# A change to a kernel

A Trainium2 kernel in Tile for eight cores. Each change is traced through the code before it is run; then its result is given, and at the end why.

## The inputs

From the reference program:

~~~python
kernel_name = 'mk_seq_preln_d1_jaxref_r8_52768e'
~~~

The reference program's inputs, by name, type and shape, before any split over the cores:

~~~text
L0_attn_x: bfloat16 [2, 1024, 128]
L0_attn_Wq: bfloat16 [128, 128]
L0_attn_bq: bfloat16 [128]
L0_attn_Wk: bfloat16 [128, 128]
L0_attn_bk: bfloat16 [128]
L0_attn_Wv: bfloat16 [128, 128]
L0_attn_bv: bfloat16 [128]
L0_attn_Wp: bfloat16 [128, 128]
L0_attn_bp: bfloat16 [128]
L0_attn_rel_bias_table: bfloat16 [32, 16]
L0_ffn_Wr: bfloat16 [128, 8]
L0_ffn_norm_w: bfloat16 [8, 128]
L0_ffn_Wg: bfloat16 [8, 128, 256]
L0_ffn_Wu: bfloat16 [8, 128, 256]
L0_ffn_Wd: bfloat16 [8, 256, 128]
L0_ffn_f_norm: bfloat16 [128]
L0_ffn_fWg: bfloat16 [128, 64]
L0_ffn_fWu: bfloat16 [128, 64]
L0_ffn_fWd: bfloat16 [64, 128]
~~~

## The kernel

This version passes the check below. Parts that the changes do not touch are left out, as marked.

~~~python
import math
import ml_dtypes
import numpy as np
import concourse.bass as bass
from concourse import mybir
from concourse.kernels.custom_comms.mesh import tile_mesh_einops_device
F32 = mybir.dt.float32
FR = mybir.dt.float32r
BF = mybir.dt.bfloat16
AF = mybir.ActivationFunctionType
OP = mybir.AluOpType
GROUPS = [list(range(8))]
SCALE = 1.0 / math.sqrt(8.0)
NEAR = 240
EPS2 = 1e-11 / (1 + 1e-6)
QK2_MAX = (66.0 / SCALE) ** 2
TABLE_MAX = 6.0 / (2 * SCALE)
def input_shard_spec():
    cols = ("core_b", "hbm")
    return {
        "L0_attn_x": ("core_a", None, None),
        "L0_attn_Wq": (None, cols),
        "L0_attn_Wk": (None, cols),
        "L0_attn_Wv": (None, cols),
        "L0_attn_bq": (cols,),
        "L0_attn_bk": (cols,),
        "L0_attn_rel_bias_table": (None, cols),
    }
def _bucket(n):
    n = np.maximum(n, 0)
    ns = np.maximum(n, 1).astype(np.float32)
    big = 16 + (np.log(ns / np.float32(16)) / np.float32(math.log(8.0)) * np.float32(16)).astype(np.int32)
    return np.where(n < 16, n, np.minimum(big, 31))
# ... lines 34 to 42 left out
    eye = np.eye(128, dtype=np.float32)
# ... lines 44 to 60 left out
def kernel(tc, ins, outs):
    with tc.manual_schedule():
        _body(tc, ins, outs)
def _body(tc, ins, outs):
# ... lines 65 to 72 left out
    scr = nc.dram_tensor("toep", [4, 128 + NEAR], BF, kind="Internal")
    scr2 = nc.dram_tensor("toep_full", [4, 2047], BF, kind="Internal")
    A = lambda n: ins["L0_attn_" + n]
    M = lambda n: ins["L0_ffn_" + n]
    x = A("x")
    out = outs[0]
    V, S, G, T = nc.vector, nc.scalar, nc.gpsimd, nc.tensor
    AX = mybir.AxisListType.X
# ... lines 81 to 88 left out
    ):
        xn_ = [wk.tile([128, 4, 128], BF, name=f"x{v}") for v in range(2)]
        xsrc = lambda v: x[0, 512 * v:512 * v + 512, :].rearrange("(j p) c -> p j c", p=128)
        ident = cp.tile([128, 128], BF, name="ident")
        w = cp.tile([128, 96], BF, name="w")
        taug = cp.tile([33, 4], BF, name="taug")
        t31 = cp.tile([1, 4], BF, name="t31")
        oh = cp.tile([33, 128 + NEAR], BF, name="oh")
        bqk = cp.tile([128, 64], BF, name="bqk")
        cs = cp.tile([128, 8, 16], F32, name="cs")
        c2 = cp.tile([128, 768], BF, name="c2")
        rev_t = cp.tile([128, 128], BF, name="rev_t")
# ... lines 101 to 110 left out
        G.dma_start(out=taug[0:32, :], in_=A("rel_bias_table")[:, :])
        nc.sync.dma_start(out=cs[:], in_=c_cs[:, :, :])
        G.dma_start(out=t31[:], in_=A("rel_bias_table")[31:32, :])
# ... lines 114 to 116 left out
        avg = cp.tile([128, 128], BF, name="avg")
        V.memset(avg[:], 1.0 / 128)
        warm = cp.tile([1, 1], F32, name="warm")
        V.memset(warm[:], 0.0)
        S.preload_act_table_set("natural_log_exp_and_others")
        S.activation(out=warm[:], in_=warm[:], func=AF.Exp)
        ones = cp.tile([1, 128], BF, name="ones")
        V.memset(ones[:], 1.0)
        mones = cp.tile([1, 128], BF, name="mones")
        V.memset(mones[:], -1.0)
        Qn = wk.tile([128, 8, 4, 32], BF, name="Qn")
        Kn = wk.tile([128, 8, 4, 32], BF, name="Kn")
        V.memset(Qn[:].rearrange("p j a c -> p (j a) c")[:, :, 24:32], 0.0)
        V.memset(Kn[:].rearrange("p j a c -> p (j a) c")[:, :, 24:32], 0.0)
        Vx = cp.tile([128, 8, 4, 36], FR, name="Vx")
        pwe3 = cp.tile([128, 3], F32, name="pwe3")
# ... lines 133 to 136 left out
        G.memset(bass.AP(tensor=v0.tensor, offset=v0.offset + 32, ap=[v0.ap[0], [144, 8], [37, 4]]), 1.0)
        vfr = Vx[:]
        wc = wk.tile([128, 96], F32, name="wc")
        whl = cp.tile([128, 2, 96], BF, name="whl")
        def centre():
            wm = pms.tile([128, 96], F32, name="wm", tag="ms")
            T.matmul(wm[:], lhsT=avg[:], rhs=w[:], start=True, stop=True)
            V.tensor_tensor(out=wc[:], in0=w[:], in1=wm[:], op=OP.subtract)
            V.tensor_copy(out=whl[:, 0, :], in_=wc[:])
            V.tensor_tensor(out=whl[:, 1, :], in0=wc[:], in1=whl[:, 0, :], op=OP.subtract)
        QT = cp.tile([128, 1024], BF, name="QT")
        KT = cp.tile([128, 1024], BF, name="KT")
        xT = wk.tile([128, 8, 128], BF, name="xT")
        L = [dict(), dict()]
        def ln_stats(v, js=range(4)):
            d = L[v]
            if "st" not in d:
                d["st"] = wk.tile([128, 4, 6], F32, name=f"st{v}")
            for j in js:
                V.bn_stats(out=d["st"][:, j, :], in_=xn_[v][:, j, :])
        def ln_rstd(v):
            d = L[v]
            st = d["st"]
            dm = wk.tile([128, 4], F32, name=f"dm{v}")
            sv = wk.tile([128, 4], F32, name=f"sv{v}")
            rs = wk.tile([128, 4], F32, name=f"rs{v}")
# ... lines 163 to 167 left out
            lv = wk.tile([128, 4], F32, name=f"lv{v}")
# ... lines 169 to 171 left out
        def ln_xT(v, eng):
            xps = psc.tile([128, 4, 128], BF, name=f"xps{v}", tag="sc")
            for j in range(4):
                T.transpose(out=xps[:, j, :], in_=xn_[v][:, j, :], identity=ident[:])
            if eng is S:
                S.copy(out=xT[:, 4 * v:4 * v + 4, :], in_=xps[:])
            else:
                V.tensor_copy(out=xT[:, 4 * v:4 * v + 4, :], in_=xps[:])
        def ln_proj(v):
            pj = (pms if v else psc).tile([128, 4, 128], F32, name=f"pj{v}", tag="ms" if v else "sc")
            pqk = pj[:].rearrange("p j c -> p (j c)")[:, 0:256].rearrange("p (j c) -> p j c", c=64)
            pv_ = pj[:].rearrange("p j c -> p (j c)")[:, 256:384].rearrange("p (j c) -> p j c", c=32)
            for j in range(4):
                for s_ in range(2):
                    T.matmul(pqk[:, j, :], lhsT=xT[:, 4 * v + j, :], rhs=whl[:, s_, 0:64], start=s_ == 0 and j == 0, stop=False)
                    T.matmul(pv_[:, j, :], lhsT=xT[:, 4 * v + j, :], rhs=whl[:, s_, 64:96], start=False, stop=s_ == 1 and j == 3)
            L[v]["pqk"], L[v]["pv"], L[v]["pj"] = pqk, pv_, pj
        def rope_bias(v, eng, eng0=None):
            J0 = 4 * v
            csv = cs[:, J0:J0 + 4, :]
            tb = lambda lo, hi: csv[:, :, lo:hi].unsqueeze(2).to_broadcast([128, 4, 8, hi - lo])
            bc = wk.tile([128, 4, 8, 8], F32, name=f"bc{v}")
            bt = wk.tile([128, 4, 8, 8], F32, name=f"bt{v}")
            bv_ = bqk[:].rearrange("p (h d) -> p h d", d=8).unsqueeze(1)
            (eng0 or eng).tensor_tensor(out=bc[:], in0=bv_.to_broadcast([128, 4, 8, 8]), in1=tb(0, 8), op=OP.mult)
            eng.tensor_tensor(out=bt[:, :, :, 0:4], in0=bv_[:, :, :, 4:8].to_broadcast([128, 4, 8, 4]), in1=tb(8, 12), op=OP.mult)
            eng.tensor_tensor(out=bt[:, :, :, 4:8], in0=bv_[:, :, :, 0:4].to_broadcast([128, 4, 8, 4]), in1=tb(12, 16), op=OP.mult)
            eng.tensor_tensor(out=bc[:], in0=bc[:], in1=bt[:], op=OP.add)
            L[v]["bc"] = bc
        def rope(v):
            d = L[v]
            pqk, rs = d["pqk"], d["rs"]
            csr = wk.tile([128, 4, 16], F32, name=f"csr{v}")
# ... lines 205 to 207 left out
            m1 = wk.tile([128, 4, 8, 8], F32, name=f"m1{v}")
            m2 = wk.tile([128, 4, 8, 8], F32, name=f"m2{v}")
# ... lines 210 to 214 left out
        def rope_end(v):
            d = L[v]
            m1 = d["m1"]
            rp = wk.tile([128, 2, 4, 32], F32, name=f"rp{v}")
            V.tensor_tensor(
                out=rp[:].rearrange("p q j c -> p j q c"),
                in0=m1[:].rearrange("p j (q a) d -> p j q (a d)", q=2),
                in1=d["bc"][:].rearrange("p j (q a) d -> p j q (a d)", q=2), op=OP.add)
            d["rp"] = rp
        def v_evac(v):
            V.tensor_tensor(
                out=bass.AP(tensor=vfr.tensor, offset=vfr.offset + 576 * v, ap=[vfr.ap[0], [144, 4], [44, 4], [1, 8]]),
                in0=L[v]["pv"].rearrange("p j (a d) -> p j a d", d=8),
                in1=L[v]["rs"][:].unsqueeze(2).unsqueeze(3).to_broadcast([128, 4, 4, 8]), op=OP.mult)
        def hilo(v, qc, kc, mid=None):
            J0 = 4 * v
            rp = L[v]["rp"]
# ... lines 232 to 242 left out
        def qkT0(mid):
            qps = psc.tile([128, 4, 128], BF, name="qps", tag="sc")
            kps = psc.tile([128, 4, 128], BF, name="kps", tag="sc")
            for j in range(4):
                T.transpose(out=qps[:, j, :], in_=Qn[:, j].rearrange("p a c -> p (a c)"), identity=ident[:])
            for j in range(4):
                T.transpose(out=kps[:, j, :], in_=Kn[:, j].rearrange("p a c -> p (a c)"), identity=ident[:])
            V.tensor_copy(out=QT[:, 0:512], in_=qps[:].rearrange("p j t -> p (j t)"))
            S.copy(out=KT[:, 0:512], in_=kps[:].rearrange("p j t -> p (j t)"))
            mid()
        qkb = []
        def qT1():
            both = pms.tile([128, 2, 4, 128], BF, name="qk_ps", tag="ms")
            qkb.append(both)
            for j in range(4):
                T.transpose(out=both[:, 0, j, :], in_=Qn[:, 4 + j].rearrange("p a c -> p (a c)"), identity=ident[:])
            V.tensor_copy(out=QT[:, 512:1024], in_=both[:, 0].rearrange("p j t -> p (j t)"))
        def kT1():
            both = qkb[0]
            for j in range(4):
                T.transpose(out=both[:, 1, j, :], in_=Kn[:, 4 + j].rearrange("p a c -> p (a c)"), identity=ident[:])
            V.tensor_copy(out=KT[:, 512:1024], in_=both[:, 1].rearrange("p j t -> p (j t)"))
        hank = wk.tile([128, 4, NEAR], BF, name="hank")
        EB = cp.tile([128, 4, NEAR], F32, name="EB")
        fsbt = []
        def toeplitz():
            fps = ppv.tile([4, 128 + NEAR], F32, name="fps", tag="pv")
            T.matmul(fps[:], lhsT=taug[:], rhs=oh[:], start=True, stop=True)
            fsb = wk.tile([4, 128 + NEAR], BF, name="fsb")
            fsbt.append(fsb)
            S.copy(out=fsb[:], in_=fps[:])
            nc.sync.dma_start(out=scr[:, :], in_=fsb[:])
            sa = scr[:, :]
            nc.sync.dma_start(out=hank[:], in_=bass.AP(tensor=sa.tensor, offset=0, ap=[[1, 128], [128 + NEAR, 4], [1, NEAR]]))
        epst = [None, None]
        def near_factor(h, step):
            if step == 0:
                eps_ = ppv.tile([128, 2, NEAR], F32, name=f"eps{h}", tag="pv")
                epst[h] = eps_
                T.matmul(eps_[:], lhsT=rev, rhs=hank[:, 2 * h:2 * h + 2, :], start=True, stop=False)
                T.matmul(eps_[:], lhsT=mones[:], rhs=t31[:, 2 * h:2 * h + 2].unsqueeze(2).to_broadcast([1, 2, NEAR]), start=False, stop=True)
            else:
                S.activation(out=EB[:, 2 * h:2 * h + 2, :], in_=epst[h][:], func=AF.Exp, scale=SCALE)
        def spin(n):
            d = psc.tile([128, 2, 512], F32, name=f"spin{len(spins)}", tag="sc")
            spins.append(d)
            for _ in range(n):
                T.matmul(d[:, 0, 0:128], lhsT=ident[:], rhs=ident[:], start=True, stop=True)
        def spin_pj(n):
            for _ in range(n):
                T.matmul(L[1]["pj"][:, 3, :], lhsT=ident[:], rhs=ident[:], start=True, stop=True)
        spins = []
        ln_stats(0)
        ln_rstd(0)
        ln_xT(0, S)
        toeplitz()
        spin(4)
        centre()
        spin(6)
        rope_bias(0, G, V)
        ln_stats(1, [0])
        ln_proj(0)
        ln_xT(1, S)
        spin(4)
        ln_proj(1)
        rope(0)
        rope_end(0)
        spin(10)
        hilo(0, S.copy, G.tensor_copy, mid=lambda: ln_stats(1, [1]))
        ln_stats(1, [2, 3])
        rope_bias(1, G)
        qkT0(lambda: ln_rstd(1))
        pid = nc.sync.partition_id()
        eye = cp.tile([128, 128], F32, name="eye")
        wp = cp.tile([128, 128], BF, name="wp")
        bvb = cp.tile([128, 1], BF, name="bvb")
        bpr = cp.tile([1, 128], BF, name="bpr")
        xs = wk.tile([128, 8, 32], BF, name="xs")
        nc.sync.dma_start(out=c2[:], in_=c_2[:, 128:896])
        nc.sync.dma_start(out=xs[:], in_=x[0, :, :].rearrange("(i p) c -> p i c", p=128)[:, :, bass.ds((pid % 4) * 32, 32)])
        nc.sync.dma_start(out=eye[:], in_=c_eye[:, :])
        nc.sync.dma_start(out=wp[:], in_=A("Wp")[:, :])
        nc.sync.dma_start(out=bvb[:], in_=A("bv")[:].unsqueeze(1))
        nc.sync.dma_start(out=bpr[:], in_=A("bp")[:].unsqueeze(0))
        wr_b = cp.tile([128, 8], BF, name="wr_b")
        nc.sync.dma_start(out=wr_b[:], in_=M("Wr")[:, :])
        nwt = cp.tile([128, 9], BF, name="nwt")
        nc.sync.dma_start(out=nwt[:, 0:8], in_=M("norm_w")[:, :].rearrange("e c -> c e"))
        nc.sync.dma_start(out=nwt[:, 8:9], in_=M("f_norm")[:].unsqueeze(1))
        wgu_r = wk.tile([128, 8, 2, 256], BF, name="wgu_r")
        fgu_r = wk.tile([128, 2, 64], BF, name="fgu_r")
        wd = cp.tile([128, 8, 2, 128], BF, name="wd")
        fwd = cp.tile([64, 128], BF, name="fwd")
        nc.sync.dma_start(out=wgu_r[:, :, 0, :], in_=M("Wg").rearrange("e c f -> c e f"))
        nc.sync.dma_start(out=wgu_r[:, :, 1, :], in_=M("Wu").rearrange("e c f -> c e f"))
        nc.sync.dma_start(out=fgu_r[:, 0, :], in_=M("fWg")[:, :])
        nc.sync.dma_start(out=fgu_r[:, 1, :], in_=M("fWu")[:, :])
        nc.sync.dma_start(out=wd[:], in_=M("Wd").rearrange("e (k p) h -> p e k h", p=128))
        nc.sync.dma_start(out=fwd[:], in_=M("fWd")[:, :])
        smask = cp.tile([128, 8], F32, name="smask")
        nc.sync.dma_start(out=smask[:], in_=c_sm[bass.ds(pid, 1), :].to_broadcast([128, 8]))
        wgu = cp.tile([128, 8, 2, 256], BF, name="wgu")
        fgu = cp.tile([128, 2, 64], BF, name="fgu")
        nwf = cp.tile([128, 9], F32, name="nwf")
        wr = cp.tile([128, 8], F32, name="wr")
        xrx = wk.tile([128, 8, 32], BF, name="xrx")
        ohb = wk.tile([128, 2, 8], BF, name="ohb")
        bvm = wk.tile([128, 128], BF, name="bvm")
        def x_exchange():
            tile_mesh_einops_device(tc, xrx[:], xs[:], rearrange="R (t S) i c -> S (i t) R c", replica_groups=GROUPS)
        def small_consts():
            G.tensor_copy(out=bvm[:], in_=bvb[:].to_broadcast([128, 128]))
            G.tensor_copy(out=wr[:], in_=wr_b[:])
            G.tensor_scalar(out=nwf[:], in0=nwt[:], scalar1=(1 + 1e-6) ** -0.5, scalar2=None, op0=OP.mult)
        def scale_w(e):
            V.tensor_scalar(out=wgu[:, e], in0=wgu_r[:, e], scalar1=nwf[:, e:e + 1], scalar2=None, op0=OP.mult)
            if e == 7:
                V.tensor_scalar(out=fgu[:], in0=fgu_r[:], scalar1=nwf[:, 8:9], scalar2=None, op0=OP.mult)
        pairs = []
        for v in range(2):
            c0 = 512 * v
            tl = []
            for J in range(4 + 4 * v):
                qs = max(128 * J, c0)
                it = (J, qs, c0 + 512 - qs, 256 if J == 3 + 4 * v else 0)
                if it[3]:
                    tl[-1].append(it)
                else:
                    tl.append([it])
            if v:
                tl = tl[4:] + tl[3::-1]
            for ti, items in enumerate(tl):
                pairs.append(dict(v=v, items=items, first=ti == 0, last=ti == len(tl) - 1, tot=items[-1][3] + items[-1][2],
                                  c0=c0, nm=f"{v}_{items[0][0]}", s=[None, None], P=[None, None]))
        pvt = [None, None]
        def scores(m):
            if m >= len(pairs):
                return
            d = pairs[m]
            for pr in range(2):
                d["s"][pr] = psc.tile([128, 2, 512], F32, name=f"s{d['nm']}_{pr}", tag="sc")
            nI = len(d["items"])
            for k, (J, qs, wdt, off) in enumerate(d["items"]):
                for a in range(4):
                    T.matmul(d["s"][a // 2][:, a % 2, off:off + wdt], lhsT=KT[32 * a:32 * a + 32, 128 * J:128 * J + 128],
                             rhs=QT[32 * a:32 * a + 32, qs:qs + wdt], start=k == 0, stop=k == nI - 1, tile_position=(32 * a, 0))
        def expo(m, pr):
            d = pairs[m]
            P = pp.tile([128, 2, 512], FR, name=f"P{d['nm']}_{pr}", tag="P")
            d["P"][pr] = P
            S.activation(out=P[:, :, 0:d["tot"]], in_=d["s"][pr][:, :, 0:d["tot"]], func=AF.Exp, scale=SCALE)
        def near(m, pr, eng):
            d = pairs[m]
            for (J, qs, wdt, off) in d["items"]:
                u0 = qs - 128 * J
                nw = min(NEAR - u0, wdt)
                if nw > 0:
                    sl = d["P"][pr][:, :, off:off + nw]
                    eng.tensor_tensor(out=sl, in0=sl.bitcast(F32), in1=EB[:, 2 * pr:2 * pr + 2, u0:u0 + nw], op=OP.mult)
        def pvmm(m, prs=(0, 1)):
            if m < 0:
                return
            d = pairs[m]
            if d["first"] and 0 in prs:
                pvt[d["v"]] = ppv.tile([36, 512], F32, name=f"pv{d['v']}", tag="pv")
            pv = pvt[d["v"]]
            c0 = d["c0"]
            for pr in prs:
                for k, (J, qs, wdt, off) in enumerate(d["items"]):
                    for i in range(2):
                        T.matmul(pv[:, qs - c0:qs - c0 + wdt], lhsT=Vx[:, J, 2 * pr + i, :], rhs=d["P"][pr][:, i, off:off + wdt],
                                 start=d["first"] and pr == 0 and i == 0 and k == 0, stop=d["last"] and pr == 1 and i == 1 and k == len(d["items"]) - 1)
        yrt = [None, None]
        ysbt = [None, None]
        def y_evac(v):
            pv = pvt[v]
            ysb = wk.tile([36, 512], F32, name=f"ysb{v}")
            ysbt[v] = ysb
            V.tensor_copy(out=ysb[:, 0:256], in_=pv[:, 0:256])
            if v:
                S.copy(out=ysb[:, 256:512], in_=pv[:, 256:512])
            else:
                V.tensor_copy(out=ysb[:, 256:512], in_=pv[:, 256:512])
        def y_out(v):
            ysb = ysbt[v]
            yt = pms.tile([128, 4, 36], F32, name=f"yt{v}", tag="ms")
            for i in range(4):
                T.transpose(out=yt[:, i, :], in_=ysb[:, 128 * i:128 * i + 128], identity=eye[0:36, 0:36])
            rec = wk.tile([128, 4, 4], F32, name=f"rec{v}")
            V.reciprocal(out=rec[:], in_=yt[:, :, 32:36])
            yn = wk.tile([128, 4, 32], F32, name=f"yn{v}")
            V.tensor_tensor(
                out=yn[:].rearrange("p i (a d) -> p i a d", d=8), in0=yt[:, :, 0:32].rearrange("p i (a d) -> p i a d", d=8),
                in1=rec[:].unsqueeze(3).to_broadcast([128, 4, 4, 8]), op=OP.mult)
            V.copy_predicated(out=yfb[v].rearrange("p i c -> p (i c)"), mask=ok[:].to_broadcast([128, 128]), data=yn[:].rearrange("p i c -> p (i c)"))
            yn = yfb[v]
            yr = wk.tile([64, 8, 32], F32, name=f"yr{v}")
            tile_mesh_einops_device(tc, yr[:], yn, rearrange="R (t S) i c -> S (i t) R c", replica_groups=GROUPS)
            yrt[v] = yr
        mx = wk.tile([128, 2, 2], F32, name="mx")
        m3 = wk.tile([128, 3], F32, name="m3")
        G.memset(m3[:], 0.0)
        ok = wk.tile([128, 1], mybir.dt.int32, name="ok")
        yfb_all = cp.tile([128, 8, 32], F32, name="yfb")
        yfb = [yfb_all[:, 4 * v:4 * v + 4, :] for v in range(2)]
        G.memset(yfb_all[:], 0.0)
        def guard_sq(v):
            sq = wk.tile([128, 256], F32, name=f"sq{v}")
            rpf = L[v]["rp"][:].rearrange("p q j c -> p (q j c)")
            G.tensor_tensor(out=sq[:], in0=rpf, in1=rpf, op=OP.mult)
            L[v]["sq"] = sq
        def guard_max(v):
            n2 = wk.tile([128, 32], F32, name=f"n2{v}")
            V.reduce_sum(out=n2[:], in_=L[v]["sq"][:].rearrange("p (n d) -> p n d", d=8), axis=AX)
            V.reduce_max(out=mx[:, v, :], in_=n2[:].rearrange("p (q n) -> p q n", q=2), axis=AX)
        def guard_all(step):
            if step == 0:
                V.tensor_tensor(out=m3[:, 0:2], in0=mx[:, 0, :], in1=mx[:, 1, :], op=OP.max)
                V.tensor_reduce(out=m3[0:32, 2:3], in_=taug[0:32, :], axis=AX, op=OP.max, apply_absolute_value=True)
                return
            mt = pms.tile([3, 128], F32, name="mt", tag="ms")
            T.transpose(out=mt[:], in_=m3[:], identity=eye[:])
            m1_ = wk.tile([3, 1], F32, name="m1_")
            V.reduce_max(out=m1_[:], in_=mt[:], axis=AX)
            L[0]["m1_"] = m1_
        def guard_flag(step):
            if step == 0:
                mb = pms.tile([128, 3], F32, name="mb", tag="ms")
                T.matmul(mb[:], lhsT=L[0]["m1_"][:].to_broadcast([3, 128]), rhs=eye[0:3, 0:3], start=True, stop=True)
                L[0]["mb"] = mb
                return
            mb = L[0]["mb"]
            fl = wk.tile([128, 4], F32, name="fl")
            V.tensor_copy(out=fl[:, 0:3], in_=mb[:])
            V.tensor_scalar(out=fl[:, 3:4], in0=fl[:, 0:1], scalar1=fl[:, 1:2], scalar2=QK2_MAX, op0=OP.mult, op1=OP.is_le)
            V.tensor_scalar(out=ok[:], in0=fl[:, 2:3], scalar1=TABLE_MAX, scalar2=fl[:, 3:4], op0=OP.is_le, op1=OP.mult)
        def exact_attention():
            fA = pms.tile([128, 512], F32, name="fA", tag="ms")
            fB = ppv.tile([128, 512], F32, name="fB", tag="pv")
            flag = nc.values_load(ok[0:1, 0:1], skip_runtime_bounds_check_because="only compared with 0")
            with tc.If(flag == 0):
                n0 = 1023 - 127
                frow = wk.tile([4, 2047], BF, name="frow")
                G.memset(frow[:, 0:n0], -1e30)
                V.tensor_copy(out=frow[:, n0:n0 + 128 + NEAR], in_=fsbt[0][:])
                V.tensor_copy(out=frow[:, n0 + 128 + NEAR:], in_=fsbt[0][:, 127 + NEAR:128 + NEAR].to_broadcast([4, 2047 - n0 - 128 - NEAR]))
                nc.sync.dma_start(out=scr2[:, :], in_=frow[:])
                BH = wk.tile([128, 4, 1920], BF, name="BH")
                sa = scr2[:, :]
                nc.sync.dma_start(out=BH[:], in_=bass.AP(tensor=sa.tensor, offset=0, ap=[[1, 128], [2047, 4], [1, 1920]]))
                m = wk.tile([128, 2], F32, name="fm")
                P = wk.tile([128, 1024], F32, name="fP")
                PT = wk.tile([128, 4, 128], FR, name="fPT")
                QB = wk.tile([128, 128], BF, name="QB")
                hm = wk.tile([128, 4], F32, name="hm")
                G.memset(hm[:], 0.0)
                for a in range(4):
                    G.memset(hm[32 * a:32 * a + 32, a:a + 1], 1.0)
                with tc.For_i(0, 8) as I:
                    for a in range(4):
                        V.tensor_scalar(out=QB[:], in0=QT[:, bass.ds(I * 128, 128)], scalar1=hm[:, a:a + 1], scalar2=None, op0=OP.mult)
                        for c in (0, 512):
                            r0, r1 = 1023 - c, 511 - c
                            T.matmul((fB if c else fA)[:], lhsT=QB[:], rhs=KT[:, r0:r1 if r1 >= 0 else None:-1], start=True, stop=False)
                            T.matmul((fB if c else fA)[:], lhsT=ident[:], rhs=BH[:, a, bass.ds(I * 128 + c, 512)], start=False, stop=True)
                        V.reduce_max(out=m[:, 0:1], in_=fA[:], axis=AX)
                        V.reduce_max(out=m[:, 1:2], in_=fB[:], axis=AX)
                        V.tensor_scalar(out=m[:, 1:2], in0=m[:, 0:1], scalar1=m[:, 1:2], scalar2=-SCALE, op0=OP.max, op1=OP.mult)
                        S.activation(out=P[:, 512:1024], in_=fA[:, ::-1], func=AF.Exp, scale=SCALE, bias=m[:, 1:2])
                        S.activation(out=P[:, 0:512], in_=fB[:, ::-1], func=AF.Exp, scale=SCALE, bias=m[:, 1:2])
                        for g in (0, 4):
                            for j in range(g, g + 4):
                                T.transpose(out=fA[:, 128 * (j - g):128 * (j - g) + 128], in_=P[:, 128 * j:128 * j + 128], identity=eye[:])
                            V.tensor_copy(out=PT[:].rearrange("p j q -> p (j q)"), in_=fA[:])
                            for j in range(g, g + 4):
                                T.matmul(fB[:, 0:36], lhsT=PT[:, j - g, :], rhs=Vx[:, j, a, :], start=j == 0, stop=j == 7)
                        V.reciprocal(out=m[:, 0:1], in_=fB[:, 32 + a:33 + a])
                        V.tensor_scalar(out=yfb_all[:].rearrange("p i c -> p (i c)")[:, bass.ds(I * 32 + 8 * a, 8)],
                                        in0=fB[:, 8 * a:8 * a + 8], scalar1=m[:, 0:1], scalar2=None, op0=OP.mult)
        R = [dict(), dict()]
        def route_units(v):
            d = R[v]
            def u0():
                yr = yrt[v]
                yz = pms.tile([128, 2, 128], F32, name=f"yz{v}", tag="ms")
                for b in range(2):
                    T.transpose(out=yz[:, 0, 64 * b:64 * b + 64], in_=yr[:, 4 * b:4 * b + 4, :].rearrange("p r c -> p (r c)"), identity=eye[0:64, 0:64])
                z = yz[:, 1, :]
                T.matmul(z, lhsT=bvm[:], rhs=wp[:], start=True, stop=False)
                T.matmul(z, lhsT=ones[:], rhs=bpr[:], start=False, stop=False)
                for b in range(2):
                    T.matmul(z, lhsT=sel(v, b), rhs=xrx[:, 4 * b:4 * b + 4, :].rearrange("p r c -> p (r c)"), start=False, stop=False)
                d["yp"], d["z"] = yz[:, 0, :], z
            def u1():
                yh = wk.tile([128, 128], BF, name=f"yh{v}")
                yl = wk.tile([128, 128], BF, name=f"yl{v}")
                if v:
                    S.copy(out=yh[:], in_=d["yp"])
                else:
                    V.tensor_copy(out=yh[:], in_=d["yp"])
                V.tensor_tensor(out=yl[:], in0=d["yp"], in1=yh[:], op=OP.subtract)
                d["yh"], d["yl"] = yh, yl
            def u2():
                T.matmul(d["z"], lhsT=d["yh"][:], rhs=wp[:], start=False, stop=False)
                T.matmul(d["z"], lhsT=d["yl"][:], rhs=wp[:], start=False, stop=True)
            def u3():
                x2 = wk.tile([128, 128], F32, name=f"x2_{v}")
                st = wk.tile([128, 6], F32, name=f"st2_{v}")
                mv = wk.tile([128, 2], F32, name=f"mv{v}")
                V.bn_stats(out=st[:], in_=d["z"])
                V.bn_aggr(out=mv[:], in_=st[:])
                pw = wk.tile([128, 3], F32, name=f"pw{v}")
                var = mv[:, 1:2]
                va = wk.tile([128, 3], F32, name=f"va{v}")
                V.tensor_scalar(out=va[:, 0:3:2], in0=var.to_broadcast([128, 2]), scalar1=EPS2, scalar2=None, op0=OP.add)
                G.tensor_tensor(out=pw[:, 0:1], in0=va[:, 0:1], in1=pwe3[:, 0:1], op=OP.pow)
                V.tensor_scalar(out=va[:, 1:2], in0=var, scalar1=1e-5, scalar2=None, op0=OP.add)
                G.tensor_tensor(out=pw[:, 1:3], in0=va[:, 1:3], in1=pwe3[:, 1:3], op=OP.pow)
                d.update(x2=x2, mv=mv, pw=pw)
            def u3x():
                S.copy(out=d["x2"][:], in_=d["z"])
            def u4():
                h = wk.tile([128, 128], F32, name=f"h{v}")
                V.tensor_scalar(out=h[:], in0=d["z"], scalar1=d["mv"][:, 0:1], scalar2=d["pw"][:, 0:1], op0=OP.subtract, op1=OP.mult)
                hp = pms.tile([128, 128], F32, name=f"hp{v}", tag="ms")
                T.transpose(out=hp[:], in_=h[:], identity=eye[:])
                d["hp"] = hp
            def u5():
                hTf = wk.tile([128, 128], F32, name=f"hTf{v}")
                hTb = wk.tile([128, 128], BF, name=f"hTb{v}")
                V.tensor_copy(out=hTb[:], in_=d["hp"][:])
                if v:
                    S.copy(out=hTf[:], in_=d["hp"][:])
                else:
                    V.tensor_copy(out=hTf[:], in_=d["hp"][:])
                d["hTb"], d["hTf"] = hTb, hTf
            def u6():
                lp = pms.tile([128, 8], F32, name=f"lp{v}", tag="ms")
                T.matmul(lp[:], lhsT=d["hTf"][:], rhs=wr[:], start=True, stop=True)
                d["lp"] = lp
            def u7():
                pw = d["pw"]
                lg = wk.tile([128, 8], F32, name=f"lg{v}")
                V.tensor_scalar(out=lg[:], in0=d["lp"][:], scalar1=pw[:, 1:2], scalar2=pw[:, 2:3], op0=OP.mult, op1=OP.mult)
                m8 = wk.tile([128, 8], F32, name=f"m8{v}")
                V.max(out=m8[:], in_=lg[:])
                lm = wk.tile([128, 8], F32, name=f"lm{v}")
                V.tensor_scalar(out=lm[:], in0=lg[:], scalar1=m8[:, 0:1], scalar2=None, op0=OP.subtract)
                ohf = wk.tile([128, 8], F32, name=f"ohf{v}")
                V.tensor_scalar(out=ohf[:], in0=lg[:], scalar1=m8[:, 1:2], scalar2=None, op0=OP.is_ge)
                V.tensor_copy(out=ohb[:, v, :], in_=ohf[:])
                d.update(lm=lm, ohf=ohf)
            def u7b():
                th = wk.tile([128, 8], F32, name=f"th{v}")
                S.activation(out=th[:], in_=d["lm"][:], func=AF.Tanh, scale=0.5)
                d["th"] = th
            def u8():
                xn = wk.tile([128, 128], F32, name=f"xn{v}")
                G.tensor_scalar(out=xn[:], in0=d["x2"][:], scalar1=d["mv"][:, 0:1], scalar2=d["pw"][:, 1:2], op0=OP.subtract, op1=OP.mult)
                base = wk.tile([128, 128], F32, name=f"base{v}")
                G.tensor_tensor(out=base[:], in0=d["x2"][:], in1=xn[:], op=OP.add)
                d.update(xn=xn, base=base)
            def u9():
                sm = wk.tile([128, 2], F32, name=f"sm{v}")
                ex = wk.tile([128, 8], F32, name=f"ex{v}")
                om = wk.tile([128, 8], F32, name=f"om{v}")
                V.tensor_scalar(out=om[:], in0=d["th"][:], scalar1=-1.0, scalar2=1.0, op0=OP.mult, op1=OP.add)
                V.reciprocal(out=om[:], in_=om[:])
                V.scalar_tensor_tensor(out=ex[:], in0=d["th"][:], scalar=1.0, in1=om[:], op0=OP.add, op1=OP.mult)
                d["ex"] = ex
                V.reduce_sum(out=sm[:, 0:1], in_=ex[:], axis=AX)
                V.reciprocal(out=sm[:, 1:2], in_=sm[:, 0:1])
                wt = wk.tile([128, 8], F32, name=f"wt{v}")
                V.scalar_tensor_tensor(out=wt[:], in0=d["ex"][:], scalar=sm[:, 1:2], in1=d["ohf"][:], op0=OP.mult, op1=OP.mult)
                sw = wk.tile([128, 1], F32, name=f"sw{v}")
                V.reduce_sum(out=sw[:], in_=wt[:], axis=AX)
                accp = wk.tile([128, 128], F32, name=f"accp{v}")
                G.tensor_scalar(out=accp[:], in0=d["xn"][:], scalar1=sw[:], scalar2=None, op0=OP.mult)
                acc = wk.tile([128, 128], F32, name=f"acc{v}")
                d.update(wt=wt, acc=acc, accp=accp)
            return [u0, u1, u2, u3, u4, u5, u6, u7, u8, u9, u3x, u7b]
        def e_up(v, g):
            d = R[v]
            if g == 4:
                gu = ppv.tile([128, 2, 256], F32, name=f"gu{v}_{g}", tag="pv")
                d["gu", g] = gu
                for k in range(2):
                    T.matmul(gu[0:64, 0, 128 * k:128 * k + 128], lhsT=fgu[:, k, :], rhs=d["hTb"][:], start=True, stop=True)
                return
            gu = psc.tile([128, 2, 512], F32, name=f"gu{v}_{g}", tag="sc")
            d["gu", g] = gu
            for k in range(2):
                for q in range(4):
                    e, f = 2 * g + q // 2, q % 2
                    T.matmul(gu[:, k, 128 * q:128 * q + 128], lhsT=wgu[:, e, k, 128 * f:128 * f + 128], rhs=d["hTb"][:], start=True, stop=True)
        def e_act(v, g):
            d = R[v]
            gu = d["gu", g]
            pr, wd_ = (64, 128) if g == 4 else (128, 512)
            ga = ap_.tile([pr, wd_], BF, name=f"ga{v}_{g}", tag="ga")
            S.activation(out=ga[:], in_=gu[0:pr, 0, 0:wd_], func=AF.Gelu)
            d["ga", g] = ga
        def e_mul(v, g):
            d = R[v]
            gu = d["gu", g]
            pr, wd_ = (64, 128) if g == 4 else (128, 512)
            at = ap_.tile([pr, wd_], BF, name=f"at{v}_{g}", tag="at")
            src = gu[0:64, 0, 128:256] if g == 4 else gu[:, 1, :]
            V.tensor_tensor(out=at[:], in0=d["ga", g][:], in1=src, op=OP.mult)
            d["at", g] = at
        def e_dn(v, g):
            d = R[v]
            at = d["at", g]
            if g == 4:
                T.matmul(d["gu", 4][:, 1, 0:128], lhsT=at[:], rhs=fwd[:], start=True, stop=True)
                return
            D = d["gu", g][:, 0, 0:256].rearrange("p (i c) -> p i c", i=2)
            d["D", g] = D
            for i in range(2):
                for f in range(2):
                    T.matmul(D[:, i, :], lhsT=at[:, 256 * i + 128 * f:256 * i + 128 * f + 128], rhs=wd[:, 2 * g + i, f, :], start=f == 0, stop=f == 1)
        def e_acc(v, g):
            d = R[v]
            if g == 4:
                fo = wk.tile([128, 128], F32, name=f"fo{v}")
                S.copy(out=fo[:], in_=d["gu", 4][:, 1, 0:128])
                d["fo"] = fo
                return
            acc, wt = d["acc"], d["wt"]
            if g == 3:
                V.tensor_tensor(out=acc[:], in0=acc[:], in1=d["accp"][:], op=OP.add)
            for i in range(2):
                e = 2 * g + i
                D = d["D", g][:, i, :]
                if i == 1 and g < 3:
                    t = ap_.tile([128, 128], F32, name=f"t{v}_{g}", tag="t")
                    S.activation(out=t[:], in_=D, func=AF.Copy, scale=wt[:, e:e + 1])
                    G.tensor_tensor(out=d["accp"][:], in0=d["accp"][:], in1=t[:], op=OP.add)
                elif e == 0:
                    V.tensor_scalar(out=acc[:], in0=D, scalar1=wt[:, e:e + 1], scalar2=None, op0=OP.mult)
                else:
                    V.scalar_tensor_tensor(out=acc[:], in0=D, scalar=wt[:, e:e + 1], in1=acc[:], op0=OP.mult, op1=OP.add)
        gat = wk.tile([128, 8, 16], BF, name="gat")
        def count_gather():
            tile_mesh_einops_device(tc, gat[:], ohb[:].rearrange("p v e -> p (v e)"), repeat="R p c -> S p R c", replica_groups=GROUPS)
        def positions():
            gs = wk.tile([128, 16], BF, name="gs")
            gl = wk.tile([128, 16], BF, name="gl")
            gmk = wk.tile([128, 8, 16], F32, name="gmk")
            with nc.allow_low_precision(reason="counts up to 8 are exact in bf16"):
                V.reduce_sum(out=gs[:], in_=gat[:].rearrange("p r c -> p c r"), axis=AX)
                G.tensor_tensor(out=gmk[:], in0=gat[:], in1=smask[:].unsqueeze(2).to_broadcast([128, 8, 16]), op=OP.mult)
                V.reduce_sum(out=gl[:], in_=gmk[:].rearrange("p r c -> p c r"), axis=AX)
            pos = pms.tile([128, 2, 8], F32, name="pos", tag="ms")
            for v in range(2):
                T.matmul(pos[:, v, :], lhsT=(lstr, a_le)[v], rhs=gs[:, 0:8], start=True, stop=False)
                T.matmul(pos[:, v, :], lhsT=(a_lt, lstr)[v], rhs=gs[:, 8:16], start=False, stop=False)
                T.matmul(pos[:, v, :], lhsT=ident[:], rhs=gl[:, 8 * v:8 * v + 8], start=False, stop=True)
            ov = wk.tile([128, 2, 2], F32, name="ov")
            dr = wk.tile([128, 2, 8], F32, name="dr")
            for v in range(2):
                V.scalar_tensor_tensor(out=dr[:, v, :], in0=pos[:, v, :], scalar=512.0, in1=R[v]["ohf"][:], op0=OP.is_ge, op1=OP.mult)
            V.reduce_max(out=ov[:, 0, :], in_=dr[:], axis=AX)
            V.tensor_scalar(out=ov[:, 1, :], in0=ov[:, 0, :], scalar1=-1.0, scalar2=1.0, op0=OP.mult, op1=OP.add)
            for v in range(2):
                R[v]["ov"], R[v]["nov"] = ov[:, 0, v:v + 1], ov[:, 1, v:v + 1]
        def fin_base(v):
            d = R[v]
            fb = wk.tile([128, 128], F32, name=f"fb{v}")
            G.tensor_scalar(out=fb[:], in0=d["fo"][:], scalar1=d["ov"], scalar2=None, op0=OP.mult)
            G.tensor_tensor(out=fb[:], in0=fb[:], in1=d["base"][:], op=OP.add)
            d["fb"] = fb
        def final(v):
            d = R[v]
            res = wk.tile([128, 128], BF, name=f"res{v}")
            V.scalar_tensor_tensor(out=res[:], in0=d["acc"][:], scalar=d["nov"], in1=d["fb"][:], op0=OP.mult, op1=OP.add)
            ev = wk.tile([128, 8, 128], BF, name=f"ev{v}")
            tile_mesh_einops_device(tc, ev[:], res[:], repeat="R p c -> S p R c", replica_groups=GROUPS)
            for b in range(2):
                nc.sync.dma_start(out=out[b, 512 * v:512 * v + 512, :].rearrange("(k r) c -> k r c", r=8), in_=ev[64 * b:64 * b + 64])
        r0, r1 = route_units(0), route_units(1)
        NP = len(pairs)
        spin(8)
        scores(0)
        expo(0, 0)
        x_exchange()
        rope(1)
        guard_sq(0)
        rope_end(1)
        near_factor(0, 0)
        expo(0, 1)
        scores(1)
        spin_pj(12)
        near_factor(0, 1)
        near_factor(1, 0)
        hilo(1, V.tensor_copy, G.tensor_copy)
        expo(1, 0)
        near_factor(1, 1)
        scores(2)
        qT1()
        guard_sq(1)
        guard_max(0)
        kT1()
        expo(1, 1)
        guard_max(1)
        small_consts()
        near(0, 0, V)
        near(0, 1, G)
        guard_all(0)
        near(1, 0, V)
        near(1, 1, G)
        expo(2, 0)
        scores(3)
        pvmm(0)
        guard_all(1)
        expo(2, 1)
        near(2, 0, V)
        near(2, 1, G)
        expo(3, 0)
        scores(4)
        pvmm(1)
        guard_flag(0)
        guard_flag(1)
        expo(3, 1)
        near(3, 0, V)
        near(3, 1, G)
        expo(4, 0)
        scores(5)
        pvmm(2)
        y_evac(0)
        exact_attention()
        expo(4, 1)
        near(4, 0, V)
        near(4, 1, G)
        expo(5, 0)
        scores(6)
        y_out(0)
        pvmm(3)
        expo(5, 1)
        near(5, 0, V)
        near(5, 1, G)
        scale_w(0)
        expo(6, 0)
        scores(7)
        pvmm(4)
        expo(6, 1)
        near(6, 0, V)
        near(6, 1, G)
        scale_w(1)
        expo(7, 0)
        scores(8)
        r0[0]()
        pvmm(5)
        r0[1]()
        scale_w(2)
        expo(7, 1)
        pvmm(6)
        scale_w(3)
        expo(8, 0)
        scores(9)
        r0[2]()
        r0[3]()
        pvmm(7)
        expo(8, 1)
        scale_w(4)
        scale_w(5)
        r0[4]()
        r0[5]()
        expo(9, 0)
        pvmm(8)
        expo(9, 1)
        scale_w(6)
        scale_w(7)
        r0[10]()
        pvmm(9)
        y_evac(1)
        S.preload_act_table_set("gelu_and_others")
        y_out(1)
        e_up(0, 0)
        r0[6]()
        r0[7]()
        e_act(0, 0)
        r0[11]()
        e_up(0, 1)
        e_mul(0, 0)
        e_act(0, 1)
        e_dn(0, 0)
        e_up(0, 4)
        e_act(0, 4)
        r0[8]()
        r0[9]()
        e_mul(0, 1)
        e_dn(0, 1)
        e_mul(0, 4)
        e_dn(0, 4)
        e_acc(0, 0)
        r1[0]()
        r1[1]()
        e_up(0, 2)
        r1[2]()
        e_act(0, 2)
        e_acc(0, 1)
        r1[3]()
        e_acc(0, 4)
        e_mul(0, 2)
        e_up(0, 3)
        e_dn(0, 2)
        e_act(0, 3)
        r1[10]()
        r1[4]()
        e_acc(0, 2)
        r1[5]()
        e_up(1, 0)
        e_act(1, 0)
        r1[6]()
        e_mul(0, 3)
        e_dn(0, 3)
        r1[7]()
        r1[11]()
        count_gather()
        e_up(1, 4)
        e_act(1, 4)
        e_mul(1, 0)
        e_up(1, 1)
        e_act(1, 1)
        e_dn(1, 0)
        r1[8]()
        r1[9]()
        e_acc(0, 3)
        e_acc(1, 0)
        e_mul(1, 4)
        e_dn(1, 4)
        e_up(1, 2)
        e_act(1, 2)
        e_mul(1, 1)
        e_dn(1, 1)
        e_acc(1, 4)
        e_acc(1, 1)
        e_up(1, 3)
        e_act(1, 3)
        e_mul(1, 2)
        e_dn(1, 2)
        positions()
        fin_base(0)
        fin_base(1)
        final(0)
        e_acc(1, 2)
        e_mul(1, 3)
        e_dn(1, 3)
        e_acc(1, 3)
        final(1)
~~~

## The check

Each version is built for the chip and then run in the instruction-level simulator with its race detector on. The run must end, and the outputs must be finite and agree with the reference within bounds. A version can fail by a data race, a semaphore race, a deadlock, NaN or inf, wrong values, a read of memory that it has not written, or a refusal by the build. The simulator fills memory that was never written with NaN and refuses most reads of bytes that still belong to an earlier tile. Tile gives a tile its slot at its first write; tiles of one tag take their slots in the order in which the code first writes them, while other ready work may be reordered; a deadlock over slots is found when the kernel is built.

## Change 1, to the kernel above

~~~diff
--- before.py
+++ after.py
@@ -524,7 +524,7 @@
             d = R[v]
             def u0():
                 yr = yrt[v]
-                yz = pms.tile([128, 2, 128], F32, name=f"yz{v}", tag="ms")
+                yz = pms.tile([128, 4, 128], F32, name=f"yz{v}", tag="ms")
                 for b in range(2):
                     T.transpose(out=yz[:, 0, 64 * b:64 * b + 64], in_=yr[:, 4 * b:4 * b + 4, :].rearrange("p r c -> p (r c)"), identity=eye[0:64, 0:64])
                 z = yz[:, 1, :]
@@ -532,7 +532,7 @@
                 T.matmul(z, lhsT=ones[:], rhs=bpr[:], start=False, stop=False)
                 for b in range(2):
                     T.matmul(z, lhsT=sel(v, b), rhs=xrx[:, 4 * b:4 * b + 4, :].rearrange("p r c -> p (r c)"), start=False, stop=False)
-                d["yp"], d["z"] = yz[:, 0, :], z
+                d["yp"], d["z"], d["yz"] = yz[:, 0, :], z, yz
             def u1():
                 yh = wk.tile([128, 128], BF, name=f"yh{v}")
                 yl = wk.tile([128, 128], BF, name=f"yl{v}")
@@ -559,40 +559,48 @@
                 V.tensor_scalar(out=va[:, 1:2], in0=var, scalar1=1e-5, scalar2=None, op0=OP.add)
                 G.tensor_tensor(out=pw[:, 1:3], in0=va[:, 1:3], in1=pwe3[:, 1:3], op=OP.pow)
                 d.update(x2=x2, mv=mv, pw=pw)
+            def spin_yz(n):
+                for _ in range(n):
+                    T.matmul(d["yz"][:, 3, :], lhsT=ident[:], rhs=ident[:], start=True, stop=True)
+            d["spin"] = spin_yz
             def u3x():
                 S.copy(out=d["x2"][:], in_=d["z"])
             def u4():
                 h = wk.tile([128, 128], F32, name=f"h{v}")
                 V.tensor_scalar(out=h[:], in0=d["z"], scalar1=d["mv"][:, 0:1], scalar2=d["pw"][:, 0:1], op0=OP.subtract, op1=OP.mult)
-                hp = pms.tile([128, 128], F32, name=f"hp{v}", tag="ms")
-                T.transpose(out=hp[:], in_=h[:], identity=eye[:])
-                d["hp"] = hp
+                d["hp"] = d["yz"][:, 2, :]
+                T.transpose(out=d["hp"], in_=h[:], identity=eye[:])
             def u5():
                 hTf = wk.tile([128, 128], F32, name=f"hTf{v}")
                 hTb = wk.tile([128, 128], BF, name=f"hTb{v}")
-                V.tensor_copy(out=hTb[:], in_=d["hp"][:])
+                V.tensor_copy(out=hTb[:], in_=d["hp"])
                 if v:
-                    S.copy(out=hTf[:], in_=d["hp"][:])
+                    S.copy(out=hTf[:], in_=d["hp"])
                 else:
-                    V.tensor_copy(out=hTf[:], in_=d["hp"][:])
+                    V.tensor_copy(out=hTf[:], in_=d["hp"])
                 d["hTb"], d["hTf"] = hTb, hTf
             def u6():
-                lp = pms.tile([128, 8], F32, name=f"lp{v}", tag="ms")
-                T.matmul(lp[:], lhsT=d["hTf"][:], rhs=wr[:], start=True, stop=True)
+                lp = d["yz"][:, 0, 0:8]
+                T.matmul(lp, lhsT=d["hTf"][:], rhs=wr[:], start=True, stop=True)
                 d["lp"] = lp
             def u7():
                 pw = d["pw"]
                 lg = wk.tile([128, 8], F32, name=f"lg{v}")
-                V.tensor_scalar(out=lg[:], in0=d["lp"][:], scalar1=pw[:, 1:2], scalar2=pw[:, 2:3], op0=OP.mult, op1=OP.mult)
+                V.tensor_scalar(out=lg[:], in0=d["lp"], scalar1=pw[:, 1:2], scalar2=pw[:, 2:3], op0=OP.mult, op1=OP.mult)
                 m8 = wk.tile([128, 8], F32, name=f"m8{v}")
                 V.max(out=m8[:], in_=lg[:])
                 lm = wk.tile([128, 8], F32, name=f"lm{v}")
                 V.tensor_scalar(out=lm[:], in0=lg[:], scalar1=m8[:, 0:1], scalar2=None, op0=OP.subtract)
                 ohf = wk.tile([128, 8], F32, name=f"ohf{v}")
                 V.tensor_scalar(out=ohf[:], in0=lg[:], scalar1=m8[:, 1:2], scalar2=None, op0=OP.is_ge)
+                d.update(lm=lm, ohf=ohf)
                 V.tensor_copy(out=ohb[:, v, :], in_=ohf[:])
-                d.update(lm=lm, ohf=ohf)
             def u7b():
+                if v == 0:
+                    ex = wk.tile([128, 8], F32, name="ex0")
+                    S.activation(out=ex[:], in_=d["lm"][:], func=AF.Exp)
+                    d["ex"] = ex
+                    return
                 th = wk.tile([128, 8], F32, name=f"th{v}")
                 S.activation(out=th[:], in_=d["lm"][:], func=AF.Tanh, scale=0.5)
                 d["th"] = th
@@ -604,23 +612,27 @@
                 d.update(xn=xn, base=base)
             def u9():
                 sm = wk.tile([128, 2], F32, name=f"sm{v}")
-                ex = wk.tile([128, 8], F32, name=f"ex{v}")
-                om = wk.tile([128, 8], F32, name=f"om{v}")
-                V.tensor_scalar(out=om[:], in0=d["th"][:], scalar1=-1.0, scalar2=1.0, op0=OP.mult, op1=OP.add)
-                V.reciprocal(out=om[:], in_=om[:])
-                V.scalar_tensor_tensor(out=ex[:], in0=d["th"][:], scalar=1.0, in1=om[:], op0=OP.add, op1=OP.mult)
-                d["ex"] = ex
+                if v:
+                    ex = wk.tile([128, 8], F32, name="ex1")
+                    om = wk.tile([128, 8], F32, name="om1")
+                    V.tensor_scalar(out=om[:], in0=d["th"][:], scalar1=-1.0, scalar2=1.0, op0=OP.mult, op1=OP.add)
+                    V.reciprocal(out=om[:], in_=om[:])
+                    V.scalar_tensor_tensor(out=ex[:], in0=d["th"][:], scalar=1.0, in1=om[:], op0=OP.add, op1=OP.mult)
+                    d["ex"] = ex
+                ex = d["ex"]
                 V.reduce_sum(out=sm[:, 0:1], in_=ex[:], axis=AX)
                 V.reciprocal(out=sm[:, 1:2], in_=sm[:, 0:1])
                 wt = wk.tile([128, 8], F32, name=f"wt{v}")
                 V.scalar_tensor_tensor(out=wt[:], in0=d["ex"][:], scalar=sm[:, 1:2], in1=d["ohf"][:], op0=OP.mult, op1=OP.mult)
                 sw = wk.tile([128, 1], F32, name=f"sw{v}")
                 V.reduce_sum(out=sw[:], in_=wt[:], axis=AX)
+                acc = wk.tile([128, 128], F32, name=f"acc{v}")
+                d.update(wt=wt, acc=acc, sw=sw)
+            def u9p():
                 accp = wk.tile([128, 128], F32, name=f"accp{v}")
-                G.tensor_scalar(out=accp[:], in0=d["xn"][:], scalar1=sw[:], scalar2=None, op0=OP.mult)
-                acc = wk.tile([128, 128], F32, name=f"acc{v}")
-                d.update(wt=wt, acc=acc, accp=accp)
-            return [u0, u1, u2, u3, u4, u5, u6, u7, u8, u9, u3x, u7b]
+                G.tensor_scalar(out=accp[:], in0=d["xn"][:], scalar1=d["sw"][:], scalar2=None, op0=OP.mult)
+                d["accp"] = accp
+            return [u0, u1, u2, u3, u4, u5, u6, u7, u8, u9, u3x, u7b, u9p]
         def e_up(v, g):
             d = R[v]
             if g == 4:
@@ -719,7 +731,7 @@
             ev = wk.tile([128, 8, 128], BF, name=f"ev{v}")
             tile_mesh_einops_device(tc, ev[:], res[:], repeat="R p c -> S p R c", replica_groups=GROUPS)
             for b in range(2):
-                nc.sync.dma_start(out=out[b, 512 * v:512 * v + 512, :].rearrange("(k r) c -> k r c", r=8), in_=ev[64 * b:64 * b + 64])
+                (nc.scalar if v and b else nc.sync).dma_start(out=out[b, 512 * v:512 * v + 512, :].rearrange("(k r) c -> k r c", r=8), in_=ev[64 * b:64 * b + 64])
         r0, r1 = route_units(0), route_units(1)
         NP = len(pairs)
         spin(8)
@@ -744,41 +756,44 @@
         guard_max(0)
         kT1()
         expo(1, 1)
-        guard_max(1)
-        small_consts()
         near(0, 0, V)
         near(0, 1, G)
+        guard_max(1)
         guard_all(0)
         near(1, 0, V)
         near(1, 1, G)
         expo(2, 0)
         scores(3)
-        pvmm(0)
-        guard_all(1)
+        pvmm(0, (0,))
         expo(2, 1)
         near(2, 0, V)
         near(2, 1, G)
+        small_consts()
         expo(3, 0)
         scores(4)
-        pvmm(1)
-        guard_flag(0)
-        guard_flag(1)
+        pvmm(0, (1,))
+        guard_all(1)
+        pvmm(1, (0,))
         expo(3, 1)
         near(3, 0, V)
         near(3, 1, G)
         expo(4, 0)
         scores(5)
-        pvmm(2)
-        y_evac(0)
-        exact_attention()
+        guard_flag(0)
+        guard_flag(1)
+        pvmm(1, (1,))
+        pvmm(2, (0,))
         expo(4, 1)
         near(4, 0, V)
         near(4, 1, G)
         expo(5, 0)
         scores(6)
+        pvmm(2, (1,))
+        y_evac(0)
+        expo(5, 1)
+        exact_attention()
         y_out(0)
         pvmm(3)
-        expo(5, 1)
         near(5, 0, V)
         near(5, 1, G)
         scale_w(0)
@@ -792,102 +807,105 @@
         expo(7, 0)
         scores(8)
         r0[0]()
+        r0[1]()
         pvmm(5)
-        r0[1]()
+        r0[2]()
+        r0[3]()
         scale_w(2)
         expo(7, 1)
         pvmm(6)
         scale_w(3)
         expo(8, 0)
         scores(9)
-        r0[2]()
-        r0[3]()
+        r0[4]()
+        r0[5]()
         pvmm(7)
         expo(8, 1)
+        r0[6]()
+        r0[7]()
         scale_w(4)
         scale_w(5)
-        r0[4]()
-        r0[5]()
         expo(9, 0)
         pvmm(8)
         expo(9, 1)
         scale_w(6)
         scale_w(7)
-        r0[10]()
+        r0[11]()
+        r0[9]()
         pvmm(9)
         y_evac(1)
+        r0[10]()
         S.preload_act_table_set("gelu_and_others")
+        e_up(0, 0)
         y_out(1)
-        e_up(0, 0)
-        r0[6]()
-        r0[7]()
         e_act(0, 0)
-        r0[11]()
         e_up(0, 1)
-        e_mul(0, 0)
         e_act(0, 1)
-        e_dn(0, 0)
         e_up(0, 4)
         e_act(0, 4)
+        e_up(0, 2)
+        e_act(0, 2)
         r0[8]()
-        r0[9]()
+        r0[12]()
+        e_mul(0, 0)
+        e_dn(0, 0)
         e_mul(0, 1)
         e_dn(0, 1)
         e_mul(0, 4)
         e_dn(0, 4)
         e_acc(0, 0)
+        e_mul(0, 2)
         r1[0]()
+        e_up(0, 3)
+        e_dn(0, 2)
         r1[1]()
-        e_up(0, 2)
         r1[2]()
-        e_act(0, 2)
+        e_act(0, 3)
         e_acc(0, 1)
         r1[3]()
+        r1[10]()
+        R[1]["spin"](10)
         e_acc(0, 4)
-        e_mul(0, 2)
-        e_up(0, 3)
-        e_dn(0, 2)
-        e_act(0, 3)
-        r1[10]()
+        e_mul(0, 3)
+        e_dn(0, 3)
         r1[4]()
         e_acc(0, 2)
         r1[5]()
         e_up(1, 0)
         e_act(1, 0)
         r1[6]()
-        e_mul(0, 3)
-        e_dn(0, 3)
+        e_up(1, 4)
+        e_act(1, 4)
+        e_acc(0, 3)
         r1[7]()
         r1[11]()
         count_gather()
-        e_up(1, 4)
-        e_act(1, 4)
-        e_mul(1, 0)
         e_up(1, 1)
         e_act(1, 1)
+        e_mul(1, 0)
         e_dn(1, 0)
+        r1[9]()
         r1[8]()
-        r1[9]()
-        e_acc(0, 3)
-        e_acc(1, 0)
+        r1[12]()
         e_mul(1, 4)
         e_dn(1, 4)
+        e_mul(1, 1)
+        e_dn(1, 1)
+        e_acc(1, 0)
         e_up(1, 2)
         e_act(1, 2)
-        e_mul(1, 1)
-        e_dn(1, 1)
         e_acc(1, 4)
         e_acc(1, 1)
+        e_mul(1, 2)
+        e_dn(1, 2)
         e_up(1, 3)
         e_act(1, 3)
-        e_mul(1, 2)
-        e_dn(1, 2)
         positions()
-        fin_base(0)
-        fin_base(1)
-        final(0)
-        e_acc(1, 2)
         e_mul(1, 3)
         e_dn(1, 3)
+        e_acc(1, 2)
+        fin_base(0)
+        final(0)
+        fin_base(1)
         e_acc(1, 3)
         final(1)
~~~

### Trace

1. The diff in order.
- u0: `yz` grows from [128, 2, 128] to [128, 4, 128] F32, tag "ms"; the tile is also kept as `d["yz"]`.
- `spin_yz`: dummy matmuls into `yz[:, 3, :]`.
- u4, u5: `hp` becomes `yz[:, 2, :]` instead of its own "ms" tile.
- u6, u7: `lp` becomes `yz[:, 0, 0:8]`; `d.update` moves up a line.
- u7b, u9: v = 0 uses Exp into `ex0`, v = 1 keeps Tanh; `accp` moves to a new u9p, index 12.
- `final`: one store is issued by `nc.scalar`.
- Main sequence: `pvmm` is split by `prs`, the guards move, `expo(5, 1)` precedes `exact_attention()`, route 0 moves earlier, and the expert steps are reordered (tags "sc", "pv", "ga", "at", "P").

2. Does the bigger `yz` still fit one bank? 4·128·4 = 2048 bytes, exactly one 2 KiB bank. No address space is added, since PSUM tiles are padded to a bank.

3. Can the new writes harm z? z opens with `T.matmul(z, lhsT=bvm[:], rhs=wp[:], start=True, stop=False)` and closes in u2 with `stop=True`. The Trainium skill's PSUM page says a first matmul clears written-bits over the whole bank, not data. So any start in this bank between u0 and u2 would lose a partial sum. Route 0 runs u0, u1, u2 with only `pvmm(5)` between, in a "pv" bank. Route 1 has `e_up(0, 3)` and `e_dn(0, 2)` between, in "sc" banks. The hp transpose, `lp` and the spins all come after u2, and z's data stays readable for u3x. Closed by the u2 line.

4. Is something overwritten too early? `lp` covers columns 0:8 of `yp`. Its last readers are u1's copy and `V.tensor_tensor(out=yl[:], in0=d["yp"], ...)`. The matmul for `lp` depends on `hTf`, which comes through u2, so through `yh` and `yl`. `yz[:, 3, :]` has no reader. Vector or Scalar reads next to TensorE writes in this bank are the collision hazard; these are accesses to one tile, and Tile's bank tracking serializes same-bank pairs of two engines. Closed.

5. Tag "ms", in the order of first writes: wm, pj1, qk_ps, mt, mb, fA, yt0, yz0, yt1, yz1, pos. The pool declaration is left out, so the strictest case, one slot, is tried. yz0's last readers are r0[7] and `r0[10]()`, both before `y_out(1)`. yz1's last is r1[7], before `positions()`. mt follows kT1's copy, mb follows `m1_`, and fA follows `guard_flag(1)`. One slot suffices, as the hp and lp tiles no longer exist.

6. Tag "pv" with one slot: fps, eps0, eps1, pv0, fB, pv1, gu0_4, gu1_4. `y_evac(0)` precedes `exact_attention()`, which precedes `pvmm(3)`; `y_evac(1)` precedes `e_up(0, 4)`; `e_acc(0, 4)` precedes `e_up(1, 4)`. No wait points backward.

7. Tag "sc": `e_up(0, 2)` now stands before `e_dn(0, 0)` and `e_acc(0, 0)`, so gu0_0, gu0_1 and gu0_2 live together. With two slots, gu0_2 would wait for a reader of `D` that follows a later TensorE matmul: a deadlock. With three it fits, then gu0_3 follows `e_acc(0, 0)`, gu1_0 follows `e_acc(0, 1)`, gu1_1 follows `e_acc(0, 2)`, gu1_2 follows `e_acc(0, 3)`, and gu1_3 follows `e_acc(1, 0)`. The slot count is left out. Three two-bank slots plus one "ms" and one "pv" bank are 8 banks. The printed shape favours that: fA and fB come from different pools, and `spin(8)` stands right after `qkT0`, where qps and kps already hold two. This remains a risk, not a proof.

8. Tag "P": tiles are freed by `pvmm`. Before the change, `expo(5, 0)` needed P3 (2), P4 (2) and P5_0, five. Now `expo(3, 0)` finds P0_1, P1 (2), P2 (2) live, so six with P3_0. With five slots it would wait for `pvmm(0, (1,))`, behind `scores(4)`, whose second tile would wait for s3_0's reader, `expo(3, 0)` itself when "sc" has three slots: a cycle. A middle trip, `expo(4, 0)`: P1_1, P2, P3, P4_0, six. `expo(5, 0)`: P2_1, P3, P4, P5_0, six. `expo(5, 1)`: P3, P4, P5, six. `expo(6, 0)` after `pvmm(3)`: five. The peak is a constant six; the depth of `pp` is left out, so this is the second open point.

9. Does splitting `pvmm` break accumulation or names? For pair 0, prs (0,) allocates pv0 and starts; (1,) skips allocation by `0 in prs`. Pairs 0 to 2 are v = 0, and the stop falls at pair 2, pr 1, i = 1, last k. Order is 0/0, 0/1, 1/0, 1/1, 2/0, 2/1, then `y_evac(0)`. Each `near` precedes its `pvmm`. Closed.

10. Are the new names defined in time? Route 0: r0[7] gives lm and ohf, r0[11] gives ex, r0[9] gives wt, acc, sw; r0[10] gives x2, r0[8] gives xn, r0[12] gives accp, then `e_acc(0, 0)`. Route 1: r1[11] th, r1[9], r1[8], r1[12], then `e_acc(1, 0)`. `e_acc(0, 3)` adds `accp` after groups 0 to 2. Closed.

11. Is the ScalarE table right? Exp for v = 0 runs before `S.preload_act_table_set("gelu_and_others")`, under the exp set loaded at the top. Tanh for v = 1 runs after it, as it did for both before. Since tanh(x/2) gives (1+t)/(1−t) = exp(x), the weights agree.

12. Guards and constants: `guard_max(1)` still precedes `guard_all(0)`, so `mx` is complete. `guard_flag(1)` writes `ok` before `values_load`. `small_consts()` precedes `scale_w(0)` (nwf), r0[0] (bvm) and r0[6] (wr). Closed.

13. Tags "ga" and "at": four ga tiles are written before `e_mul(0, 0)`. A shorter pool only makes ScalarE wait for VectorE, and `e_mul(0, 0)` needs only ga0_0 and gu0_0, both earlier. at tiles are freed by `e_dn` right after each `e_mul`. No cycle.

14. Store on ScalarE's queue: that is a plain copy, allowed there; b = 0 and b = 1 write different `out[b]`, and `ev` is the only source. The mesh exchanges keep their order x, y0, y1, counts, final 0, final 1.

15. Weighing: data flow, accumulation and table order close on printed lines. The riskiest new access is `e_up(0, 2)` taking a third "sc" slot; the six live P tiles of step 8 are the other open point. The order `e_acc(0, 0)` before `e_up(0, 3)` and the steady six of step 8 look fitted to those depths, though their declarations are left out. The forecast is a pass, with a slot deadlock at build as the alternative.

Verdict before the run: it passes the check (chance of passing: 77 in 100).

### Result

The version passed the check.

## Why change 1 passed

A near version deadlocked:

~~~text
concourse.bass_interp.DeadlockException: Deadlock detected!
Tile hp0_823 (needed by I-824, InstMatmult from kernel.py::572) is waiting for a slot of tag 'ms' of pool 'pms' (bufs=1); all of that tag's slots are held by yz0_773.
If the tiles on a line above must be live at the same time, raise bufs= for their tag or give some of them another tag.
Core 0, ins I-827, InstTensorCopy from kernel.py::577 deadlocked waiting for instruction I-824, InstMatmult from kernel.py::572 to complete in instruction I-827
Core 0, ins I-828, InstTensorCopy from kernel.py::581 deadlocked waiting for instruction I-827, InstTensorCopy from kernel.py::577 to start in instruction I-828
[cut]
~~~

From that version to this one:

~~~diff
--- before.py
+++ after.py
@@ -569,24 +569,23 @@
                 h = wk.tile([128, 128], F32, name=f"h{v}")
                 V.tensor_scalar(out=h[:], in0=d["z"], scalar1=d["mv"][:, 0:1], scalar2=d["pw"][:, 0:1], op0=OP.subtract, op1=OP.mult)
-                hp = pms.tile([128, 128], F32, name=f"hp{v}", tag="ms")
-                T.transpose(out=hp[:], in_=h[:], identity=eye[:])
-                d["hp"] = hp
+                d["hp"] = d["yz"][:, 2, :]
+                T.transpose(out=d["hp"], in_=h[:], identity=eye[:])
             def u5():
                 hTf = wk.tile([128, 128], F32, name=f"hTf{v}")
                 hTb = wk.tile([128, 128], BF, name=f"hTb{v}")
-                V.tensor_copy(out=hTb[:], in_=d["hp"][:])
+                V.tensor_copy(out=hTb[:], in_=d["hp"])
                 if v:
-                    S.copy(out=hTf[:], in_=d["hp"][:])
+                    S.copy(out=hTf[:], in_=d["hp"])
                 else:
-                    V.tensor_copy(out=hTf[:], in_=d["hp"][:])
+                    V.tensor_copy(out=hTf[:], in_=d["hp"])
                 d["hTb"], d["hTf"] = hTb, hTf
             def u6():
-                lp = pms.tile([128, 8], F32, name=f"lp{v}", tag="ms")
-                T.matmul(lp[:], lhsT=d["hTf"][:], rhs=wr[:], start=True, stop=True)
+                lp = d["yz"][:, 0, 0:8]
+                T.matmul(lp, lhsT=d["hTf"][:], rhs=wr[:], start=True, stop=True)
                 d["lp"] = lp
             def u7():
                 pw = d["pw"]
                 lg = wk.tile([128, 8], F32, name=f"lg{v}")
-                V.tensor_scalar(out=lg[:], in0=d["lp"][:], scalar1=pw[:, 1:2], scalar2=pw[:, 2:3], op0=OP.mult, op1=OP.mult)
+                V.tensor_scalar(out=lg[:], in0=d["lp"], scalar1=pw[:, 1:2], scalar2=pw[:, 2:3], op0=OP.mult, op1=OP.mult)
                 m8 = wk.tile([128, 8], F32, name=f"m8{v}")
                 V.max(out=m8[:], in_=lg[:])
~~~

The weak point is the single "ms" slot while `yz0` stays live. `u3x` reads `z` by `S.copy(out=d["x2"][:], in_=d["z"])`, and `r0[10]()` now stands after `r0[11]()`. So `yz0` cannot be released until ScalarE has passed the route-0 Exp of `d["lm"]`.

In the near version u4 wrote a new tile, `hp0`. It needs the slot `yz0` holds; the message says so: pool 'pms' (bufs=1), all slots held by `yz0_773`. The likely rest of the cycle, cut from the message: the release waits for the `x2` copy, which sits behind the Exp on ScalarE's in-order queue; the Exp needs `lm`, hence `lp`, `hTf` and the `hp0` transpose. The two tensor copies named, I-827 and I-828, are the u5 readers of `hp0`.

`d["hp"] = d["yz"][:, 2, :]` and `lp = d["yz"][:, 0, 0:8]` ask for no slot, so neither waits for `yz0`'s release; the next "ms" tile, `yt1`, is first written after `r0[10]()`. Column block 2 is otherwise unused, and `lp` overwrites `yp` only after `yh` and `yl` were made.

The kernel before the change kept a separate `hp0` safely: `r0[10]()` preceded `r0[11]()`, and no ScalarE instruction before it needed `hp0`. That there is one slot and that `yz0` holds it comes from the message; that a tile keeps its slot until its last access is Tile's rule.

On a chip. No chip run of this version is shown, and a pass in the simulator leaves that open.

The trace in hindsight. The forecast was right. Step 5 decided it: it tried one slot, named `r0[10]()` as a last reader of `yz0`, and noted that the hp and lp tiles are gone; it did not trace the Exp-before-copy cycle that a separate `hp0` would close.

Step 13 is false in "freed by `e_dn` right after each `e_mul`": `r1[0]()` and `e_up(0, 3)` stand between `e_mul(0, 2)` and `e_dn(0, 2)`. Its conclusion survives.

Steps 7 and 8 rested on left-out pool depths; their counts recompute, six live P tiles included. The pass settles that both depths suffice. The message confirms one "ms" slot, assumed in step 5. Step 15 ranked the "sc" slot riskiest; the near run failed on "ms".

To carry over. When a one-slot PSUM tile gains a late reader, check, if a new tile of its tag is first written before that reader, that neither the reader nor anything ahead of it on its in-order queue needs the new tile or work queued behind that tile's writer. Sub-slices of the live tile avoid the wait for a slot; they are safe if the overwritten columns have no pending reader, no accumulation group is open in that bank and the TensorE writes to that bank all come from one row tile, and Tile still makes them wait for another engine's accesses to that bank that stand before them.
